# A change to a kernel

A Trainium2 kernel in Tile for eight cores. Each change is traced through the code before it is run; then its result is given, and at the end why.

## The inputs

From the reference program:

~~~python
kernel_name = 'mk_adaln_d1_jaxref_r8_0d9c51'
~~~

The reference program's inputs, by name, type and shape, before any split over the cores:

~~~text
L0_attn_x: bfloat16 [2, 1024, 256]
L0_attn_Wq: bfloat16 [256, 256]
L0_attn_bq: bfloat16 [256]
L0_attn_Wk: bfloat16 [256, 256]
L0_attn_bk: bfloat16 [256]
L0_attn_Wv: bfloat16 [256, 256]
L0_attn_bv: bfloat16 [256]
L0_attn_Wo: bfloat16 [256, 256]
L0_attn_bo: bfloat16 [256]
L0_ffn_gate_w: bfloat16 [32, 256]
L0_ffn_w1: bfloat16 [32, 256, 176]
L0_ffn_w2: bfloat16 [32, 176, 256]
L0_ffn_w3: bfloat16 [32, 256, 176]
L0_ffn_sw1: bfloat16 [256, 352]
L0_ffn_sw2: bfloat16 [352, 256]
L0_ffn_sw3: bfloat16 [256, 352]
L0_c: bfloat16 [2, 256]
L0_wmod: bfloat16 [256, 1536]
~~~

## The kernel

This version passes the check below.

~~~python
import numpy as np
import concourse.bass as bass
import concourse.tile as tile
from concourse import mybir
import ml_dtypes
BF = mybir.dt.bfloat16
F32 = mybir.dt.float32
ACTF = mybir.ActivationFunctionType
ALU = mybir.AluOpType
AX = mybir.AxisListType
GROUPS = [list(range(8))]
NE = 32
NI = 176
CAP = 256.0
TINY = float(np.finfo(np.float32).tiny)
def input_shard_spec():
    ax = ("core_a", "core_b", "hbm")
    return {
        "L0_attn_x": (None, ax, None),
        "L0_attn_Wq": (None, ax),
        "L0_attn_Wk": (None, ax),
        "L0_attn_Wv": (None, ax),
        "L0_attn_bq": (ax,),
        "L0_attn_bk": (ax,),
        "L0_ffn_w1": (ax, None, None),
        "L0_ffn_w3": (ax, None, None),
    }
def _tables():
    bf = ml_dtypes.bfloat16
    ratio = np.float32(2.0 ** (-8.0 / 16))
    slopes = (ratio ** np.arange(1, 17, dtype=np.float32)).astype(np.float32)
    dist = np.arange(1 - 1024, 1, dtype=np.float32)
    auxr = np.zeros((8, 7, 1024), np.float32)
    for g in range(8):
        auxr[g, 0] = 1.0
        for h in range(2):
            v = (np.float32(4.0) * slopes[2 * g + h] * dist).astype(np.float32)
            hi = v.astype(bf).astype(np.float32)
            r = v - hi
            mid = r.astype(bf).astype(np.float32)
            lo = r - mid
            auxr[g, 1 + 3 * h] = hi
            auxr[g, 2 + 3 * h] = mid
            auxr[g, 3 + 3 * h] = lo
    auxl = np.zeros((7, 128), np.float32)
    for h in range(2):
        q0, k0 = 32 * h, 64 + 32 * h
        auxl[0, q0 + 16:q0 + 19] = 1.0
        auxl[0, k0 + 19:k0 + 22] = 1.0
        auxl[1 + 3 * h, q0 + 19] = -1.0
        for i in range(3):
            auxl[1 + 3 * h + i, k0 + 16 + i] = 1.0
    cw = np.zeros((8, 2, 16), np.float32)
    for p in range(8):
        cw[p, 0, 0:8] = np.arange(8) < p
        cw[p, 1, 0:8] = 1.0
        cw[p, 1, 8:16] = np.arange(8) < p
    ident = np.eye(128, dtype=np.float32)
    neg = -30000.0
    mkk = np.tril(np.full((128, 128), neg, np.float32), -1)
    tri = np.triu(np.ones((128, 128), np.float32), 1)
    ones = np.ones((128, 128), np.float32)
    sel = np.zeros((128, 128), np.float32)
    for h in range(2):
        sel[32 * h:32 * h + 16, h] = 1.0
        sel[64 + 32 * h:64 + 32 * h + 16, 2 + h] = 1.0
    mats = np.stack([ident, mkk, ones, tri, sel, mkk.T], axis=1)
    cw = np.ascontiguousarray(np.broadcast_to(cw[:, None], (8, 128, 2, 16)))
    return auxr.astype(bf), auxl.astype(bf), cw, mats.astype(bf)
def kernel(tc, ins, outs):
    nc = tc.nc
    x = ins["L0_attn_x"]
    out = outs[0]
    auxr_np, auxl_np, cw_np, mats_np = _tables()
    auxr_d = nc.inline_tensor(auxr_np, name="auxrtab")
    auxl_d = nc.inline_tensor(auxl_np, name="auxltab")
    cw_d = nc.inline_tensor(cw_np, name="cwtab")
    negi_d = nc.inline_tensor(np.ascontiguousarray(np.broadcast_to(-np.arange(1, 33, dtype=np.float32), (128, 32))), name="negitab")
    mats_d = nc.inline_tensor(mats_np, name="matstab")
    from contextlib import ExitStack
    with ExitStack() as st:
        sb = st.enter_context(tc.sbuf_pool(name="sb", bufs=1))
        wk = st.enter_context(tc.sbuf_pool(name="wk", bufs=2))
        ps = st.enter_context(tc.psum_pool(name="ps", bufs=1))
        BANK = 2048
        def big(name):
            return ps.tile([128, 1024], F32, name=name, tag="S", bufs=3, offset=0)
        def bank(name, tag, k, bufs=1, dt=F32):
            return ps.tile([128, 512 if dt == F32 else 1024], dt, name=name, tag=tag, bufs=bufs, offset=k * BANK)
        def coll(dst, src, **kw):
            with tc.collective(replica_groups=GROUPS, shared_outs=[dst], sems=1) as cc:
                (r,) = cc.sems
                inc = cc.remote_dma_broadcast_einops(dst, src, remote_sem=r, **kw)
                cc.wait_inc(r, inc, acquire=[dst])
        wz = sb.tile([128, 512], BF, name="wz")
        nc.vector.memset(wz[:], 0.0)
        xo = sb.tile([128, 2, 256], BF, name="xo")
        nc.sync.dma_start(out=xo[:], in_=x.rearrange("b p d -> p b d"))
        c2 = sb.tile([2, 256], BF, name="c2")
        nc.scalar.dma_start(out=c2[:], in_=ins["L0_c"][:, :])
        mats = sb.tile([128, 6, 128], BF, name="mats")
        nc.sync.dma_start(out=mats[:], in_=mats_d[:, :, :])
        ident, mkk, ones, tri, sel, mkq = [mats[:, i, :] for i in range(6)]
        wmod = sb.tile([128, 2, 1536], BF, name="wmod")
        wmsrc = ins["L0_wmod"].rearrange("(j p) m -> p j m", p=128)
        nc.sync.dma_start(out=wmod[:, :, 0:512], in_=wmsrc[:, :, 0:512])
        auxl = sb.tile([128, 128], BF, name="auxl")
        nc.vector.memset(auxl[:], 0.0)
        brow = sb.tile([1, 2, 32], BF, name="brow")
        wqkv = sb.tile([128, 3, 2, 32], BF, name="wqkv")
        for i, n in enumerate(["Wq", "Wk", "Wv"]):
            nc.sync.dma_start(out=wqkv[:, i], in_=ins["L0_attn_" + n].rearrange("(j p) m -> p j m", p=128))
        for i, n in enumerate(["bq", "bk"]):
            nc.sync.dma_start(out=brow[:, i, :], in_=ins["L0_attn_" + n].rearrange("(o m) -> o m", o=1))
        w13m = sb.tile([128, 2, 4, 2, NI], BF, name="w13m")
        w13src = [ins["L0_ffn_" + n].rearrange("e (p j) i -> p e j i", j=2) for n in ["w1", "w3"]]
        pid = nc.sync.partition_id()
        auxr = sb.tile([128, 1024], BF, name="auxr")
        nc.vector.memset(auxr[:], 0.0)
        nc.sync.dma_start(out=auxr[0:7, :], in_=auxr_d[bass.ds(pid, 1), :, :].rearrange("g p t -> p (g t)"))
        wo = sb.tile([128, 2, 256], BF, name="wo")
        bvc = sb.tile([128, 2], BF, name="bvc")
        bor = sb.tile([1, 256], BF, name="bor")
        gw = sb.tile([32, 256], BF, name="gw")
        cwt = sb.tile([128, 2, 16], F32, name="cwt")
        negi = sb.tile([128, 32], F32, name="negi")
        def load_small(_):
            return [
                nc.sync.dma_start(out=w13m[:, 1], in_=w13src[1]),
                nc.sync.dma_start(out=wmod[:, :, 512:1536], in_=wmsrc[:, :, 512:1536]),
                nc.sync.dma_start(out=wo[:], in_=ins["L0_attn_Wo"].rearrange("(j p) m -> p j m", p=128)),
                nc.sync.dma_start(out=bvc[:], in_=ins["L0_attn_bv"].rearrange("(j p) -> p j", p=128)),
                nc.sync.dma_start(out=bor[:], in_=ins["L0_attn_bo"].rearrange("(o m) -> o m", o=1)),
                nc.sync.dma_start(out=gw[:], in_=ins["L0_ffn_gate_w"][:, :]),
                nc.sync.dma_start(out=cwt[:], in_=cw_d[bass.ds(pid, 1), :, :, :].rearrange("g p a k -> p (g a) k")),
                nc.sync.dma_start(out=negi[:], in_=negi_d[:, :]),
            ]
        w13 = [sb.tile([128, 4, 8, 352], BF, name="w13q%d" % q) for q in range(2)]
        w13o = [sb.tile([128, 4, 352], BF, name="w13o%d" % q) for q in range(2)]
        w2s = sb.tile([128, 47, 256], BF, name="w2s")
        sw13 = sb.tile([128, 2, 2, 352], BF, name="sw13")
        w2flat = ins["L0_ffn_w2"].rearrange("e i d -> (e i) d").rearrange("(p c) d -> p c d", c=44)
        def load_sw13(_):
            return [nc.sync.dma_start(out=sw13[:, wi], in_=ins["L0_ffn_" + n].rearrange("(p j) i -> p j i", j=2))
                    for wi, n in enumerate(["sw1", "sw3"])]
        def load_sw2(_):
            return [
                nc.sync.dma_start(out=w2s[:, 44:46, :], in_=ins["L0_ffn_sw2"][0:256, :].rearrange("(c p) d -> p c d", p=128)),
                nc.sync.dma_start(out=w2s[0:96, 46, :], in_=ins["L0_ffn_sw2"][256:352, :])]
        def load_w2(q):
            cs = [(0, 12)] if q == 0 else [(12, 28), (28, 44)]
            return [nc.sync.dma_start(out=w2s[:, c0:c1, :], in_=w2flat[:, c0:c1, :]) for c0, c1 in cs]
        def own_w13(q, wi, copy):
            for j in range(2):
                copy(out=w13o[q][:, 2 * wi + j, :].rearrange("p (e k c) -> p e k c", e=4, k=4),
                     in_=w13m[:, wi, :, j, :].rearrange("p e (k c) -> p e k c", k=4)[:, :, :, 22 * q:22 * q + 22])
        def send_w13(q, wi, n=1):
            coll(w13[q][:, 2 * wi:2 * wi + 2 * n], w13o[q][:, 2 * wi:2 * wi + 2 * n], repeat="R p a f -> S p a R f")
        mrk = sb.tile([1, 8], BF, name="mrk")
        def gated(slot, src, loads):
            m = nc.gpsimd.tensor_copy(out=mrk[:, slot:slot + 1], in_=src)
            for fn, i in loads:
                for d in fn(i):
                    tc.add_manual_dep(d.ins, m.ins.name, mybir.DependencyInfo(mybir.DependencyClass.Sync, mybir.DependencyReason.DATA), reason="weights behind the exchange")
        done = {}
        heap = []
        def start(t, gen):
            heap.append([t, len(heap), gen])
        def run():
            waiting = []
            now = 0.0
            while heap or waiting:
                assert heap, [w[0] for w in waiting]
                heap.sort(key=lambda e: (e[0], e[1]))
                t, i, gen = heap.pop(0)
                now = max(now, t)
                try:
                    r = next(gen)
                except StopIteration:
                    r = None
                if isinstance(r, str):
                    if r in done:
                        heap.append([now, i, gen])
                    else:
                        waiting.append((r, i, gen))
                elif r is not None:
                    heap.append([now + r, i, gen])
                for w in [w for w in waiting if w[0] in done]:
                    waiting.remove(w)
                    heap.append([now, w[1], w[2]])
        def half(name, dt=F32):
            t = bank(name, "m", 7)
            return t[:] if dt == F32 else t[:].bitcast(dt)
        def front(name, dt=F32):
            t = big(name)
            return t[:, 0:512] if dt == F32 else t[:, 0:512].bitcast(dt)
        st.enter_context(tc.manual_schedule())
        junk = sb.tile([1, 8], F32, name="junk")
        nc.vector.memset(junk[:], 0.0)
        nc.scalar.activation(junk[:], junk[:], ACTF.Tanh)
        mhalf = sb.tile([128, 8], F32, name="mhalf")
        nc.vector.memset(mhalf[:], -0.5)
        wqp = sb.tile([128, 2, 128], BF, name="wqp")
        nc.vector.memset(wqp[:], 0.0)
        vau, kz = [], []
        for b in range(2):
            v = sb.tile([128, 8, 2, 17], BF, name="vau%d" % b)
            nc.vector.memset(v[:], 1.0)
            vau.append(v)
            kz.append(sb.tile([128, 2, 1024], BF, name="kz%d" % b))
        nc.gpsimd.memset(kz[0][:], 0.0)
        th = sb.tile([2, 256], F32, name="th")
        nc.scalar.dma_start(out=auxl[0:7, :], in_=auxl_d[:, :])
        nc.scalar.activation(th[:], c2[:], ACTF.Tanh, scale=0.5)
        nc.scalar.dma_start(out=w13m[:, 0], in_=w13src[0])
        sc = sb.tile([2, 256], BF, name="sc")
        def rstd(dst, var):
            nc.vector.tensor_scalar_add(out=dst, in0=var, scalar1=1e-5)
            nc.gpsimd.tensor_tensor(out=dst, in0=dst, in1=mhalf[:, 0:dst.shape[1]], op=ALU.pow)
        def warm(n):
            pw = front("pw")
            for i in range(n):
                nc.tensor.matmul(pw, lhsT=wz[:, 0:128], rhs=wz[:], start=True, stop=True)
        stt = sb.tile([128, 2, 6], F32, name="stt")
        mv = sb.tile([128, 2, 2], F32, name="mv")
        rs = sb.tile([128, 2], F32, name="rs")
        for b in range(2):
            nc.vector.bn_stats(out=stt[:, b, :], in_=xo[:, b, :])
        for b in range(2):
            nc.vector.bn_aggr(out=mv[:, b, :], in_=stt[:, b, :])
        rstd(rs[:], mv[:, :, 1])
        nc.gpsimd.memset(kz[1][:], 0.0)
        nc.vector.scalar_tensor_tensor(out=th[:], in0=th[:], scalar=1.0, in1=c2[:], op0=ALU.add, op1=ALU.mult)
        nc.vector.tensor_scalar_mul(out=sc[:], in0=th[:], scalar1=0.5)
        warm(7)
        ptp = front("ptp", BF)
        for j in range(2):
            nc.tensor.transpose(ptp[:, 4 * j:4 * j + 2], sc[:, j * 128:(j + 1) * 128], ident[0:2, 0:2])
        scT = sb.tile([128, 2, 2], BF, name="scT")
        nc.vector.tensor_copy(out=scT[:], in_=ptp[:, 0:8].rearrange("p (j k) -> p j k", j=2)[:, :, 0:2])
        xn = sb.tile([128, 2, 256], BF, name="xn")
        for b in range(2):
            nc.vector.tensor_scalar(out=xn[:, b, :], in0=xo[:, b, :], scalar1=mv[:, b, 0:1], scalar2=rs[:, b:b + 1], op0=ALU.subtract, op1=ALU.mult)
        pm1 = front("pm1")
        for k in range(4):
            for j in range(2):
                nc.tensor.matmul(pm1[:, 2 * k:2 * k + 2], lhsT=wmod[:, j, k * 128:(k + 1) * 128], rhs=scT[:, j, :], start=j == 0, stop=j == 1)
        sac = sb.tile([128, 2, 2], F32, name="sac")
        cac = sb.tile([128, 2, 2], F32, name="cac")
        pm1v = pm1[:, 0:8].rearrange("p (k j r) -> p k j r", k=2, j=2)
        nc.vector.tensor_copy(out=sac[:], in_=pm1v[:, 0])
        nc.vector.tensor_scalar_add(out=cac[:], in0=pm1v[:, 1], scalar1=1.0)
        scB = sb.tile([128, 2, 2, 128], BF, name="scB")
        for j in range(2):
            nc.gpsimd.tensor_copy(out=scB[:, j], in_=scT[:, j, :].unsqueeze(2).to_broadcast([128, 2, 128]))
        hTall = []
        for b in range(2):
            pt = front("pt", BF)
            hTo = sb.tile([128, 2, 128], BF, name="hTo%d" % b)
            for j in range(2):
                nc.tensor.transpose(pt[:, j * 128:(j + 1) * 128], xn[:, b, j * 128:(j + 1) * 128], ident)
            for j in range(2):
                if b == 0:
                    nc.vector.tensor_scalar(out=hTo[:, j, :], in0=pt[:, j * 128:(j + 1) * 128], scalar1=cac[:, j, b:b + 1], scalar2=sac[:, j, b:b + 1], op0=ALU.mult, op1=ALU.add)
                else:
                    nc.scalar.activation(hTo[:, j, :], pt[:, j * 128:(j + 1) * 128], ACTF.Identity, scale=cac[:, j, b:b + 1], bias=sac[:, j, b:b + 1])
            ha = sb.tile([128, 8, 256], BF, name="hTall%d" % b)
            hTall.append((ha, hTo))
        def gather_h(b):
            ha, hTo = hTall[b]
            coll(ha[:], hTo[:].rearrange("p j t -> p (j t)"), repeat="R p f -> S p R f")
        gather_h(0)
        gated(3, hTall[1][1][0:1, 0, 0:1], [(load_small, 0)])
        gather_h(1)
        warm(6)
        for i in range(2):
            nc.vector.tensor_copy(
                out=wqp[:, :, 64 * i:64 * i + 64].rearrange("p j (h r) -> p j h r", h=2)[:, :, :, 0:16],
                in_=wqkv[:, i].rearrange("p j (h r) -> p j h r", h=2))
            nc.vector.tensor_copy(
                out=auxl[0:1, 64 * i:64 * i + 64].rearrange("p (h r) -> p h r", h=2)[:, :, 0:16],
                in_=brow[:, i, :].rearrange("p (h r) -> p h r", h=2))
        auxt = sb.tile([128, 1024], BF, name="auxt")
        for hf in range(2):
            cs = slice(hf * 512, hf * 512 + 512)
            paux = big("paux")
            nc.tensor.matmul(paux[:, 0:512], lhsT=auxl[:, :], rhs=auxr[:, cs], start=True, stop=True)
            nc.scalar.copy(auxt[:, cs], paux[:, 0:512])
        gab = sb.tile([128, 2, 2, 256], F32, name="gab")
        sbc = sb.tile([128, 2, 2], F32, name="sbc")
        cbc = sb.tile([128, 2, 2], F32, name="cbc")
        gT = sb.tile([128, 2, 32], BF, name="gT")
        bvf = sb.tile([128, 2], F32, name="bvf")
        gs = sb.tile([128, 2, 256], F32, name="gs")
        g2 = sb.tile([128, 2, 256], F32, name="g2")
        def gains(gi, off):
            pg = half("pg")
            for b in range(2):
                for j in range(2):
                    nc.tensor.matmul(pg[:, b * 256:(b + 1) * 256], lhsT=scB[:, j, b], rhs=wmod[:, j, off:off + 256], start=j == 0, stop=j == 1)
            pgv = pg.rearrange("p (b d) -> p b d", b=2)
            if gi == 0:
                nc.vector.tensor_scalar_mul(out=g2[:], in0=pgv, scalar1=2.0)
                yield 1.0
            else:
                nc.scalar.activation(g2[:], pgv, ACTF.Copy, scale=2.0)
                yield "h2T1"
                yield 0.4
            nc.vector.tensor_scalar(out=gs[:], in0=g2[:], scalar1=0.0, scalar2=-0.5, op0=ALU.is_ge, op1=ALU.add)
            yield 1.0 + 0.6 * gi
            nc.vector.scalar_tensor_tensor(out=g2[:], in0=g2[:], scalar=-1.0, in1=g2[:], op0=ALU.mult, op1=ALU.max)
            yield 1.0 + 0.6 * gi
            nc.vector.scalar_tensor_tensor(out=gab[:, gi], in0=g2[:], scalar=0.5, in1=gs[:], op0=ALU.max, op1=ALU.mult)
            done["gains%d" % gi] = 1
        def mod2():
            yield from gains(0, 512)
        def mod2b():
            pm2 = half("pm2")
            for k, off in enumerate([768, 1024]):
                for jd in range(2):
                    for j in range(2):
                        nc.tensor.matmul(pm2[:, (2 * k + jd) * 2:(2 * k + jd) * 2 + 2],
                                         lhsT=wmod[:, j, off:off + 256].rearrange("p (q j) -> p j q", j=2)[:, jd, :],
                                         rhs=scT[:, j, :], start=j == 0, stop=j == 1)
            pm2v = pm2[:, 0:8].rearrange("p (k j r) -> p k j r", k=2, j=2)
            nc.vector.tensor_copy(out=sbc[:], in_=pm2v[:, 0])
            nc.vector.tensor_scalar_add(out=cbc[:], in0=pm2v[:, 1], scalar1=1.0)
            yield 0.8
            pgt = half("pgt", BF)
            for j in range(2):
                nc.tensor.transpose(pgt[:, j * 32:(j + 1) * 32], gw[:, :].rearrange("e (q j) -> e j q", j=2)[:, j, :], ident[0:32, 0:32])
            nc.vector.tensor_copy(out=gT[:], in_=pgt[:, 0:64].rearrange("p (j e) -> p j e", j=2))
            yield 0.8
            nc.vector.tensor_copy(out=bvf[:], in_=bvc[:])
            done["mod2"] = 1
        def mod3():
            yield "exp1"
            yield 0.05
            yield from gains(1, 1280)
        ENG = [mybir.EngineType.PE, mybir.EngineType.Activation, mybir.EngineType.DVE]
        qT = [sb.tile([128, 1024], BF, name="qk%d" % b) for b in range(2)]
        kT = kz
        sq = [sb.tile([128, 1024], BF, name="sq%d" % b) for b in range(2)]
        oks = [sb.tile([1, 1], mybir.dt.int32, name="ok%d" % b) for b in range(2)]
        def qkv(b):
            ha = hTall[b][0]
            pqks = []
            for hf in range(2):
                cs = slice(hf * 512, hf * 512 + 512)
                pqk = half("pqk") if b else front("pqk") if hf == 0 else bank("pqk", "pctx", 6)[:]
                if b == 0:
                    nc.tensor.matmul(pqk, lhsT=auxl[:, :], rhs=auxr[:, cs], start=True, stop=False)
                for j in range(2):
                    nc.tensor.matmul(pqk.rearrange("p (r t) -> p r t", r=4), lhsT=wqp[:, j, :],
                                     rhs=ha[:, 4 * hf:4 * hf + 4, j * 128:(j + 1) * 128], start=b == 1 and j == 0, stop=j == 1)
                if b == 0:
                    nc.vector.tensor_copy(out=qT[b][:, cs], in_=pqk)
                    nc.scalar.copy(kT[b][0:32, 0, cs], pqk[64:96, :])
                    pqks.append(pqk)
                else:
                    nc.vector.tensor_tensor(out=qT[b][:, cs], in0=pqk, in1=auxt[:, cs], op=ALU.add)
                yield 0.7
            if b == 0:
                for hf in range(2):
                    cs = slice(hf * 512, hf * 512 + 512)
                    nc.vector.tensor_copy(out=kT[b][32:64, 1, cs], in_=pqks[hf][96:128, :])
            else:
                for h in range(2):
                    nc.gpsimd.tensor_copy(out=kT[b][32 * h:32 * h + 32, h, :], in_=qT[b][64 + 32 * h:96 + 32 * h, :])
            pv = half("pv")
            for t in range(8):
                for j in range(2):
                    nc.tensor.matmul(pv[:, t * 32:(t + 1) * 32], lhsT=ha[:, t, j * 128:(j + 1) * 128], rhs=wqkv[:, 2, j], start=j == 0, stop=j == 1)
            nc.vector.tensor_copy(out=vau[b][:, :, :, 0:16], in_=pv[:, 0:256].rearrange("p (t h r) -> p t h r", t=8, h=2))
            done["qkv%d" % b] = 1
        def scores_ok(b):
            yield "qkv%d" % b
            nc.vector.tensor_tensor(out=sq[b][:], in0=qT[b][:], in1=qT[b][:], op=ALU.mult)
            yield 1.2
            pn = half("pn")
            for t in range(8):
                nc.tensor.matmul(pn[:, t * 4:t * 4 + 4], lhsT=sq[b][:, t * 128:(t + 1) * 128], rhs=sel[:, 0:4], start=True, stop=True)
            mx = sb.tile([128, 2], BF, name="mx%d" % b)
            nc.vector.tensor_reduce(out=mx[:], in_=pn[:, 0:32].rearrange("p (t w h) -> p w t h", w=2, h=2), axis=AX.XY, op=ALU.max)
            yield 1.2
            pn = half("pn")
            for w in range(2):
                nc.tensor.matmul(pn[0:1, 128 + w * 128:256 + w * 128], lhsT=mx[:, w:w + 1], rhs=ident, start=True, stop=True)
            m1 = sb.tile([1, 2], F32, name="m1%d" % b)
            nc.vector.tensor_reduce(out=m1[:], in_=pn[0:1, 128:384].rearrange("p (w t) -> p w t", w=2), axis=AX.X, op=ALU.max)
            nc.vector.scalar_tensor_tensor(out=m1[:, 0:1], in0=m1[:, 0:1], scalar=1.0, in1=m1[:, 1:2], op0=ALU.mult, op1=ALU.mult)
            nc.vector.tensor_scalar(out=oks[b][:], in0=m1[:, 0:1], scalar1=57600.0, scalar2=None, op0=ALU.is_le)
            done["ok%d" % b] = 1
        def true_max(b, sp):
            mcol = wk.tile([128, 8, 128], BF, name="mcol", bufs=1)
            nc.vector.memset(mcol[:], 0.0)
            for h in range(2):
                for qi in range(8):
                    n = (qi + 1) * 128
                    mf = wk.tile([128, 2], F32, name="mf")
                    for c0 in range(0, n, 512):
                        w = min(512, n - c0)
                        nc.tensor.matmul(sp[:, 0:w], lhsT=qT[b][:, qi * 128:(qi + 1) * 128], rhs=kT[b][:, h, c0:c0 + w], start=True, stop=True)
                        if c0 + w == n:
                            nc.vector.tensor_tensor(out=sp[:, w - 128:w], in0=sp[:, w - 128:w], in1=mkq, op=ALU.add)
                        nc.vector.tensor_reduce(out=mf[:, c0 // 512:c0 // 512 + 1], in_=sp[:, 0:w], axis=AX.X, op=ALU.max)
                    if n > 512:
                        nc.vector.tensor_tensor(out=mf[:, 0:1], in0=mf[:, 0:1], in1=mf[:, 1:2], op=ALU.max)
                    c = 32 * h + 20
                    nc.vector.tensor_copy(out=mcol[:, qi, c:c + 1], in_=mf[:, 0:1])
                    nc.vector.tensor_tensor(out=mcol[:, qi, c + 1:c + 2], in0=mf[:, 0:1], in1=mcol[:, qi, c:c + 1], op=ALU.subtract)
            for hf in range(2):
                for t in range(4):
                    nc.tensor.matmul(sp[:, t * 128:(t + 1) * 128], lhsT=mcol[:, 4 * hf + t, :], rhs=ident, start=True, stop=True)
                hs = slice(hf * 512, hf * 512 + 512)
                nc.vector.tensor_tensor(out=qT[b][:, hs], in0=qT[b][:, hs], in1=sp[:, 0:512], op=ALU.subtract)
        def attend_true_max(b, ctx, pcs):
            sp = half("tm")
            true_max(b, sp)
            cx = wk.tile([64, 1024], BF, name="cx", bufs=1)
            nc.vector.memset(cx[:], 0.0)
            for c in range(2):
                for h in range(2):
                    for ki in range(4 * c + 4):
                        k0 = ki * 128
                        q0 = max(c * 512, k0)
                        n = c * 512 + 512 - q0
                        nc.tensor.matmul(sp[:, 0:n], lhsT=kT[b][:, h, k0:k0 + 128], rhs=qT[b][:, q0:q0 + n], start=True, stop=True)
                        if q0 == k0:
                            nc.vector.tensor_tensor(out=sp[:, 0:128], in0=sp[:, 0:128], in1=mkk, op=ALU.add)
                        p = wk.tile([128, 1024], BF, name="pTs", tag="pT%d" % (7 + ki % 2), bufs=1)
                        nc.scalar.activation(p[:, 0:n], sp[:, 0:n], ACTF.Exp, scale=0.25)
                        nc.tensor.matmul(pcs[32 * h:32 * h + 17, q0 - c * 512:512], lhsT=vau[b][:, ki, h, :], rhs=p[:, 0:n], start=ki == 0, stop=ki == 4 * c + 3)
                    nc.vector.tensor_copy(out=cx[32 * h:32 * h + 17, c * 512:c * 512 + 512], in_=pcs[32 * h:32 * h + 17, :])
            pcx = sp.bitcast(BF)
            pcxv = pcx[:, 0:512].rearrange("p (t r) -> p t r", t=8)
            for t in range(8):
                nc.tensor.transpose(pcxv[:, t, :], cx[:, t * 128:(t + 1) * 128], ident[0:64, 0:64])
            for h in range(2):
                rlf = wk.tile([128, 8], F32, name="rlf")
                nc.vector.reciprocal(out=rlf[:], in_=pcxv[:, :, 32 * h + 16])
                nc.vector.tensor_tensor(out=ctx[:, :, 16 * h:16 * h + 16], in0=pcxv[:, :, 32 * h:32 * h + 16],
                                        in1=rlf[:].unsqueeze(2).to_broadcast([128, 8, 16]), op=ALU.mult)
        ctxs = [sb.tile([128, 8, 32], BF, name="ctx%d" % b) for b in range(2)]
        COMBOS = [[(0, 0)], [(0, 1), (0, 7)], [(0, 2), (0, 6)], [(0, 3), (0, 5)], [(0, 4), (1, 4)],
                  [(1, 0)], [(1, 1), (1, 7)], [(1, 2), (1, 6)], [(1, 3), (1, 5)]]
        VALUES = [[(0, 0)], [(0, 1), (0, 7)], [(0, 2), (0, 6)], [(0, 3), (0, 5)], [(0, 4)],
                  [(1, 0), (1, 4)], [(1, 1), (1, 7)], [(1, 2), (1, 6)], [(1, 3), (1, 5)]]
        def attend(b):
            q, ctx = qT[b], ctxs[b]
            yield "qkv%d" % b
            if b:
                yield "ok1"
                okr = nc.values_load(oks[1][0:1, 0:1], engines=[mybir.EngineType.PE, mybir.EngineType.DVE])
                with tc.If(okr < 1):
                    true_max(1, half("tm"))
                yield "exp0"
            pT = {}
            pcv = []
            def scores(ci):
                sp = big("sp")
                off = 0
                for h, ki in COMBOS[ci]:
                    n = 1024 - ki * 128
                    c0 = 0
                    while c0 < n:
                        w = min(n - c0, 512 - (off + c0) % 512)
                        first = c0 == 0
                        nc.tensor.matmul(sp[:, off + c0:off + c0 + w], lhsT=kT[b][:, h, ki * 128:(ki + 1) * 128],
                                         rhs=q[:, ki * 128 + c0:ki * 128 + c0 + w], start=True, stop=not first)
                        if first:
                            nc.tensor.matmul(sp[:, off:off + 128], lhsT=ident, rhs=mkk, start=False, stop=True)
                        c0 += w
                    off += n
                p = wk.tile([128, 1024], BF, name="pT%d" % ci, tag="pT%d" % ci, bufs=1)
                nc.scalar.activation(p[:, 0:off], sp[:, 0:off], ACTF.Exp, scale=0.25)
                off = 0
                for h, ki in COMBOS[ci]:
                    pT[(h, ki)] = p[:, off:off + 1024 - ki * 128]
                    off += 1024 - ki * 128
            left = [[ki + 1 for ki in range(8)] for _ in range(2)]
            def values(h, ki):
                for qi in range(ki, 8):
                    left[h][qi] -= 1
                    nc.tensor.matmul(pcv[h][:, qi, :], lhsT=pT[(h, ki)][:, (qi - ki) * 128:(qi - ki + 1) * 128],
                                     rhs=vau[b][:, ki, h, :], start=False, stop=not any(map(sum, left)))
            for ci in range(9):
                scores(ci)
                yield 0.92
                if ci == 3:
                    if b:
                        yield "ctx0"
                    pctx = bank("pctx", "pctx", 6)
                    pcv += [pctx[:, 136 * h:136 * h + 136].rearrange("p (t r) -> p t r", t=8) for h in range(2)]
                    nc.tensor.matmul(pctx[:, 0:272], lhsT=wz[:, 0:128], rhs=wz[:, 0:272], start=True, stop=False)
                if ci > 2:
                    for h, ki in VALUES[ci - 3]:
                        values(h, ki)
            done["exp%d" % b] = 1
            for ci in (6, 7, 8):
                yield 0.1 if b else 0.9
                for h, ki in VALUES[ci]:
                    values(h, ki)
            pv4 = pctx[:, 0:272].rearrange("p (h t r) -> p t h r", h=2, t=8)
            rl = wk.tile([128, 8, 2], F32, name="rl")
            nc.vector.reciprocal(out=rl[:], in_=pv4[:, :, :, 16])
            nc.vector.tensor_tensor(out=ctx[:].rearrange("p t (h r) -> p t h r", h=2), in0=pv4[:, :, :, 0:16],
                                    in1=rl[:].unsqueeze(3).to_broadcast([128, 8, 2, 16]), op=ALU.mult)
            if b == 0:
                yield "ok0"
                yield 0.7
                okr = nc.values_load(oks[0][0:1, 0:1], engines=ENG)
                with tc.If(okr < 1):
                    attend_true_max(0, ctx, pctx)
            done["ctx%d" % b] = 1
        x1 = sb.tile([128, 2, 256], F32, name="x1")
        h2T = [sb.tile([128, 2, 128], BF, name="h2T%d" % b) for b in range(2)]
        wg = [sb.tile([128, 32], F32, name="wg%d" % b) for b in range(2)]
        wrep = [sb.tile([128, 128], BF, name="wrep%d" % b) for b in range(2)]
        cna = [sb.tile([128, 8, 32], BF, name="cna%d" % b) for b in range(2)]
        def mid(b):
            yield "ctx%d" % b
            cr = sb.tile([128, 8, 32], BF, name="cr%d" % b)
            coll(cr[:], ctxs[b][:], rearrange="R p S f -> S p R f")
            if b == 0:
                gated(0, hTall[1][0][0:1, 0, 0:1], [(load_sw13, 0)])
                send_w13(1, 0, 2)
                gated(1, hTall[1][0][0:1, 0, 0:1], [(load_sw2, 0), (load_w2, 0)])
            else:
                done["cr1"] = 1
            yield 1.6 + 1.8 * b
            cT = sb.tile([128, 256], BF, name="cT%d" % b)
            pct = half("pct", BF)
            for j in range(2):
                nc.tensor.transpose(pct[:, j * 128:(j + 1) * 128], cr[:, 4 * j:4 * j + 4, :].rearrange("p r f -> p (r f)"), ident)
            yield "mod2"
            for j in range(2):
                nc.vector.tensor_scalar_add(out=cT[:, j * 128:(j + 1) * 128], in0=pct[:, j * 128:(j + 1) * 128], scalar1=bvf[:, j:j + 1])
            yield 0.7 + 1.9 * b
            po = half("po")
            nc.tensor.matmul(po[:, 0:256], lhsT=ones[0:1, :], rhs=bor[:, :], start=True, stop=False)
            for j in range(2):
                nc.tensor.matmul(po[:, 0:256], lhsT=cT[:, j * 128:(j + 1) * 128], rhs=wo[:, j, :], start=False, stop=j == 1)
            xx = x1[:, b, :]
            nc.vector.tensor_tensor(out=xx, in0=po[:, 0:256], in1=gab[:, 0, b, :], op=ALU.mult)
            nc.vector.tensor_tensor(out=xx, in0=xx, in1=xo[:, b, :], op=ALU.add)
            stt = sb.tile([128, 6], F32, name="sttb%d" % b)
            mv = sb.tile([128, 2], F32, name="mvb%d" % b)
            rs = sb.tile([128, 1], F32, name="rsb%d" % b)
            nc.vector.bn_stats(out=stt[:], in_=xx)
            nc.vector.bn_aggr(out=mv[:], in_=stt[:])
            rstd(rs[:], mv[:, 1:2])
            done["stats%d" % b] = 1
            yield 1.9 + b
            xn2 = sb.tile([128, 2, 128], BF, name="xn2%d" % b)
            nc.vector.tensor_scalar(out=xn2[:].rearrange("p j q -> p q j"), in0=xx, scalar1=mv[:, 0:1], scalar2=rs[:], op0=ALU.subtract, op1=ALU.mult)
            yield 1.3 + 0.3 * b
            pt2 = half("pt2", BF)
            for j in range(2):
                nc.tensor.transpose(pt2[:, j * 128:(j + 1) * 128], xn2[:, j, :], ident)
            for j in range(2):
                nc.vector.tensor_scalar(out=h2T[b][:, j, :], in0=pt2[:, j * 128:(j + 1) * 128],
                                        scalar1=cbc[:, j, b:b + 1], scalar2=sbc[:, j, b:b + 1], op0=ALU.mult, op1=ALU.add)
            done["h2T%d" % b] = 1
            yield 0.9 + 0.8 * b
            plg = half("plg")
            for j in range(2):
                nc.tensor.matmul(plg[:, 0:32], lhsT=h2T[b][:, j, :], rhs=gT[:, j, :], start=j == 0, stop=j == 1)
            ew = sb.tile([128, 32], F32, name="ew%d" % b)
            mk = sb.tile([128, 32], BF, name="mk%d" % b)
            m8 = sb.tile([128, 8], F32, name="m8%d" % b)
            nm = sb.tile([128, 1], F32, name="nm%d" % b)
            ssum = sb.tile([128, 1], F32, name="ssum%d" % b)
            key = sb.tile([128, 32], F32, name="key%d" % b)
            nc.vector.tensor_reduce(out=nm[:], in_=plg[:, 0:32], axis=AX.X, op=ALU.max, negate=True)
            nc.scalar.activation(ew[:], plg[:, 0:32], ACTF.Exp, bias=nm[:], accum_out=ssum[:])
            done["ew%d" % b] = 1
            yield 1.6 * b + 0.1
            nc.vector.reciprocal(out=ssum[:], in_=ssum[:])
            nc.vector.tensor_scalar(out=ew[:], in0=ew[:], scalar1=ssum[:], scalar2=None, op0=ALU.mult)
            nc.vector.scalar_tensor_tensor(out=key[:], in0=ew[:], scalar=TINY, in1=negi[:], op0=ALU.is_lt, op1=ALU.mult)
            nc.vector.tensor_tensor(out=key[:], in0=key[:], in1=ew[:], op=ALU.add)
            nc.vector.max(out=m8[:], in_=key[:])
            nc.vector.tensor_scalar(out=mk[:], in0=key[:], scalar1=m8[:, 5:6], scalar2=None, op0=ALU.is_ge)
            yield 1.6
            pcn = half("pcn")
            nc.tensor.matmul(pcn[:, 0:32], lhsT=ones, rhs=mk[:], start=True, stop=True)
            nc.tensor.matmul(pcn[:, 32:64], lhsT=tri, rhs=mk[:], start=True, stop=True)
            cnt = sb.tile([128, 32], BF, name="cnt%d" % b)
            bas = sb.tile([128, 32], F32, name="bas%d" % b)
            bas2 = sb.tile([128, 32], F32, name="basl%d" % b)
            nc.vector.tensor_copy(out=cnt[:], in_=pcn[:, 0:32])
            nc.vector.tensor_copy(out=bas2[:], in_=pcn[:, 32:64])
            coll(cna[b][:], cnt[:], repeat="R p f -> S p R f")
            done["cna%d" % b] = 1
            nc.vector.tensor_tensor(out=wg[b][:], in0=ew[:], in1=mk[:], op=ALU.mult)
            yield 1.3 + 0.3 * b
            tmpc = sb.tile([128, 32, 8 + 8 * b], F32, name="tmpc%d" % b)
            for bb in range(b + 1):
                nc.vector.tensor_tensor(out=tmpc[:, :, 8 * bb:8 * bb + 8], in0=cna[bb][:].rearrange("p r e -> p e r"),
                                        in1=cwt[:, b, 8 * bb:8 * bb + 8].unsqueeze(1).to_broadcast([128, 32, 8]), op=ALU.mult)
            yield 0.5
            nc.vector.tensor_reduce(out=bas[:], in_=tmpc[:], axis=AX.X, op=ALU.add)
            yield 0.5
            nc.vector.tensor_tensor(out=bas[:], in0=bas2[:], in1=bas[:], op=ALU.add)
            wgb = sb.tile([128, 32, 4], BF, name="wgb%d" % b)
            nc.vector.scalar_tensor_tensor(out=wgb[:], in0=bas[:].unsqueeze(2).to_broadcast([128, 32, 4]), scalar=CAP, in1=wg[b][:].unsqueeze(2).to_broadcast([128, 32, 4]), op0=ALU.is_lt, op1=ALU.mult)
            yield 1.0 - 0.4 * b
            pwr = half("pwr")
            nc.tensor.matmul(pwr[:, 0:128], lhsT=wgb[:].rearrange("p e k -> p (e k)"), rhs=ident, start=True, stop=True)
            nc.vector.tensor_copy(out=wrep[b][:], in_=pwr[:, 0:128])
            done["wg%d" % b] = 1
        every = sb.tile([128, 2, 8, 256], BF, name="every")
        def experts(b):
            yield "h2T%d" % b
            yield "moe0" if b else "ew0"
            yield "exp1"
            slots, hid = {}, {}
            st8 = {"n": 0}
            def lhs(wi, j, c):
                if c >= 44:
                    w = min(128, 352 - (c - 44) * 128)
                    return sw13[:, wi, j, (c - 44) * 128:(c - 44) * 128 + w], w
                return w13[c // 22][:, 2 * wi + j].rearrange("p r f -> p (r f)")[:, c % 22:2816:22], 128
            def chunks(g):
                return [44, 45, 46] if g == 0 else list(range(4 * g - 4, 4 * g))
            def l1(g):
                hh = big("hh")
                for wi in range(2):
                    for i, c in enumerate(chunks(g)):
                        for j in range(2):
                            lw, w = lhs(wi, j, c)
                            nc.tensor.matmul(hh[0:w, wi * 512 + i * 128:wi * 512 + (i + 1) * 128], lhsT=lw, rhs=h2T[b][:, j, :], start=j == 0, stop=j == 1)
                sl = wk.tile([128, 512], BF, name="silu", bufs=3)
                if g == 0:
                    nc.scalar.activation(sl[:, 0:256], hh[:, 0:256], ACTF.Silu)
                    nc.scalar.activation(sl[0:96, 256:384], hh[0:96, 256:384], ACTF.Silu)
                else:
                    nc.scalar.activation(sl[:], hh[:, 0:512], ACTF.Silu)
                slots[g] = (hh, sl)
            def gate(g):
                hh, sl = slots.pop(g)
                hw = wk.tile([128, 512], BF, name="hw", bufs=12)
                hid[g] = hw
                if g == 0:
                    nc.vector.tensor_tensor(out=hw[:, 0:256], in0=hh[:, 512:768], in1=sl[:, 0:256], op=ALU.mult)
                    nc.vector.tensor_tensor(out=hw[0:96, 256:384], in0=hh[0:96, 768:896], in1=sl[0:96, 256:384], op=ALU.mult)
                else:
                    nc.vector.tensor_tensor(out=hw[:], in0=hh[:, 512:1024], in1=sl[:], op=ALU.mult)
            def route(g):
                hv = hid[g][:].rearrange("p (c t) -> p c t", c=4)
                eng = nc.gpsimd if b == 0 and g % 2 else nc.vector
                eng.tensor_tensor(out=hv, in0=hv, in1=wrep[b][:].unsqueeze(1).to_broadcast([128, 4, 128]), op=ALU.mult)
            def l2(g):
                hw = hid.pop(g)
                for i, c in enumerate(chunks(g)):
                    w = 96 if c == 46 else 128
                    nc.tensor.matmul(y[:, 0:256], lhsT=hw[0:w, i * 128:(i + 1) * 128], rhs=w2s[0:w, c, :], start=st8["n"] == 0, stop=st8["n"] == 46)
                    st8["n"] += 1
            LAG = 6 if b else 8
            y = None
            known = False
            routed = 1
            for n in range(12 + LAG):
                if n < 12:
                    l1(n)
                if n >= LAG and not known:
                    yield "wg%d" % b
                    known = True
                if 0 < n < 13:
                    gate(n - 1)
                if known:
                    for _ in range(2):
                        if routed < min(n, 12):
                            route(routed)
                            routed += 1
                if n > LAG:
                    if y is None:
                        yield "y0" if b else "ctx1"
                        y = bank("y", "pctx", 6)
                    l2(n - LAG - 1)
                if n == 11:
                    done["moe%d" % b] = 1
                yield 1.58 if LAG < n < 12 else 1.1 if n < 12 else 0.6
            l2(11)
            assert st8["n"] == 47
            yield "gains1"
            yo = wk.tile([128, 256], F32, name="yo")
            ob = wk.tile([128, 256], BF, name="ob")
            nc.vector.tensor_tensor(out=yo[:], in0=y[:, 0:256], in1=gab[:, 1, b, :], op=ALU.mult)
            nc.vector.tensor_tensor(out=ob[:], in0=yo[:], in1=x1[:, b, :], op=ALU.add)
            done["y%d" % b] = 1
            coll(every[:, b], ob[:], repeat="R p f -> S p R f")
            ov = out[b].rearrange("(r p) d -> p r d", p=128)
            nc.sync.dma_start(out=ov[:, 0:4], in_=every[:, b, 0:4, :])
            (nc.scalar if b else nc.sync).dma_start(out=ov[:, 4:8], in_=every[:, b, 4:8, :])
        def w_first():
            yield "qkv0"
            for wi in range(2):
                own_w13(0, wi, nc.vector.tensor_copy)
            send_w13(0, 0, 2)
            yield 7.0
            for wi in range(2):
                own_w13(1, wi, nc.gpsimd.tensor_copy)
            yield "cna0"
            gated(2, cna[0][0:1, 0, 0:1], [(load_w2, 1)])
        start(18.4, qkv(0))
        start(20.6, attend(0))
        start(18.0, w_first())
        start(22.4, scores_ok(0))
        start(23.0, qkv(1))
        start(22.4, scores_ok(1))
        start(25.0, attend(1))
        start(29.5, mod2())
        start(28.6, mod2b())
        start(33.5, mod3())
        start(28.0, mid(0))
        start(30.0, mid(1))
        start(30.0, experts(0))
        start(30.0, experts(1))
        run()
~~~

## The check

Each version is built for the chip and then run in the instruction-level simulator with its race detector on. The run must end, and the outputs must be finite and agree with the reference within bounds. A version can fail by a data race, a semaphore race, a deadlock, NaN or inf, wrong values, a read of memory that it has not written, or a refusal by the build. The simulator fills memory that was never written with NaN and refuses most reads of bytes that still belong to an earlier tile. Tile gives a tile its slot at its first write; tiles of one tag take their slots in the order in which the code first writes them, while other ready work may be reordered; a deadlock over slots is found when the kernel is built.

## Change 1, to the kernel above

~~~diff
--- before.py
+++ after.py
@@ -124,11 +124,13 @@
         gw = sb.tile([32, 256], BF, name="gw")
         cwt = sb.tile([128, 2, 16], F32, name="cwt")
         negi = sb.tile([128, 32], F32, name="negi")
+        nc.sync.dma_start(out=wo[:], in_=ins["L0_attn_Wo"].rearrange("(j p) m -> p j m", p=128))
+        nc.sync.dma_start(out=wmod[:, :, 512:768], in_=wmsrc[:, :, 512:768])
+        def load_mod(_):
+            return [nc.sync.dma_start(out=wmod[:, :, 768:1536], in_=wmsrc[:, :, 768:1536])]
         def load_small(_):
             return [
                 nc.sync.dma_start(out=w13m[:, 1], in_=w13src[1]),
-                nc.sync.dma_start(out=wmod[:, :, 512:1536], in_=wmsrc[:, :, 512:1536]),
-                nc.sync.dma_start(out=wo[:], in_=ins["L0_attn_Wo"].rearrange("(j p) m -> p j m", p=128)),
                 nc.sync.dma_start(out=bvc[:], in_=ins["L0_attn_bv"].rearrange("(j p) -> p j", p=128)),
                 nc.sync.dma_start(out=bor[:], in_=ins["L0_attn_bo"].rearrange("(o m) -> o m", o=1)),
                 nc.sync.dma_start(out=gw[:], in_=ins["L0_ffn_gate_w"][:, :]),
@@ -148,7 +150,7 @@
                 nc.sync.dma_start(out=w2s[:, 44:46, :], in_=ins["L0_ffn_sw2"][0:256, :].rearrange("(c p) d -> p c d", p=128)),
                 nc.sync.dma_start(out=w2s[0:96, 46, :], in_=ins["L0_ffn_sw2"][256:352, :])]
         def load_w2(q):
-            cs = [(0, 12)] if q == 0 else [(12, 28), (28, 44)]
+            cs = [(0, 12), (12, 28), (28, 44)]
             return [nc.sync.dma_start(out=w2s[:, c0:c1, :], in_=w2flat[:, c0:c1, :]) for c0, c1 in cs]
         def own_w13(q, wi, copy):
             for j in range(2):
@@ -271,7 +273,10 @@
             coll(ha[:], hTo[:].rearrange("p j t -> p (j t)"), repeat="R p f -> S p R f")
         gather_h(0)
         gated(3, hTall[1][1][0:1, 0, 0:1], [(load_small, 0)])
+        own_w13(0, 0, nc.gpsimd.tensor_copy)
         gather_h(1)
+        own_w13(0, 1, nc.gpsimd.tensor_copy)
+        send_w13(0, 0, 2)
         warm(6)
         for i in range(2):
             nc.vector.tensor_copy(
@@ -313,6 +318,8 @@
             nc.vector.scalar_tensor_tensor(out=gab[:, gi], in0=g2[:], scalar=0.5, in1=gs[:], op0=ALU.max, op1=ALU.mult)
             done["gains%d" % gi] = 1
         def mod2():
+            nc.vector.tensor_copy(out=bvf[:], in_=bvc[:])
+            done["bvf"] = 1
             yield from gains(0, 512)
         def mod2b():
             pm2 = half("pm2")
@@ -330,8 +337,6 @@
             for j in range(2):
                 nc.tensor.transpose(pgt[:, j * 32:(j + 1) * 32], gw[:, :].rearrange("e (q j) -> e j q", j=2)[:, j, :], ident[0:32, 0:32])
             nc.vector.tensor_copy(out=gT[:], in_=pgt[:, 0:64].rearrange("p (j e) -> p j e", j=2))
-            yield 0.8
-            nc.vector.tensor_copy(out=bvf[:], in_=bvc[:])
             done["mod2"] = 1
         def mod3():
             yield "exp1"
@@ -347,7 +352,7 @@
             pqks = []
             for hf in range(2):
                 cs = slice(hf * 512, hf * 512 + 512)
-                pqk = half("pqk") if b else front("pqk") if hf == 0 else bank("pqk", "pctx", 6)[:]
+                pqk = bank("pqk", "pctx", 6)[:] if hf != b else half("pqk") if b else front("pqk")
                 if b == 0:
                     nc.tensor.matmul(pqk, lhsT=auxl[:, :], rhs=auxr[:, cs], start=True, stop=False)
                 for j in range(2):
@@ -359,7 +364,9 @@
                     pqks.append(pqk)
                 else:
                     nc.vector.tensor_tensor(out=qT[b][:, cs], in0=pqk, in1=auxt[:, cs], op=ALU.add)
-                yield 0.7
+                if b == 0:
+                    yield 0.7
+            done["qk%d" % b] = 1
             if b == 0:
                 for hf in range(2):
                     cs = slice(hf * 512, hf * 512 + 512)
@@ -367,6 +374,8 @@
             else:
                 for h in range(2):
                     nc.gpsimd.tensor_copy(out=kT[b][32 * h:32 * h + 32, h, :], in_=qT[b][64 + 32 * h:96 + 32 * h, :])
+                yield "ok1"
+                yield 0.3
             pv = half("pv")
             for t in range(8):
                 for j in range(2):
@@ -374,7 +383,7 @@
             nc.vector.tensor_copy(out=vau[b][:, :, :, 0:16], in_=pv[:, 0:256].rearrange("p (t h r) -> p t h r", t=8, h=2))
             done["qkv%d" % b] = 1
         def scores_ok(b):
-            yield "qkv%d" % b
+            yield "qk%d" % b
             nc.vector.tensor_tensor(out=sq[b][:], in0=qT[b][:], in1=qT[b][:], op=ALU.mult)
             yield 1.2
             pn = half("pn")
@@ -451,6 +460,7 @@
             yield "qkv%d" % b
             if b:
                 yield "ok1"
+                yield 0.2
                 okr = nc.values_load(oks[1][0:1, 0:1], engines=[mybir.EngineType.PE, mybir.EngineType.DVE])
                 with tc.If(okr < 1):
                     true_max(1, half("tm"))
@@ -484,22 +494,24 @@
                     left[h][qi] -= 1
                     nc.tensor.matmul(pcv[h][:, qi, :], lhsT=pT[(h, ki)][:, (qi - ki) * 128:(qi - ki + 1) * 128],
                                      rhs=vau[b][:, ki, h, :], start=False, stop=not any(map(sum, left)))
+            LEAD = 4 if b else 5
+            todo = list(VALUES)
             for ci in range(9):
                 scores(ci)
-                yield 0.92
-                if ci == 3:
-                    if b:
-                        yield "ctx0"
+                yield 0.92 if b or ci > 1 else 0.02
+                if ci == LEAD:
+                    yield "ctx0" if b else "qk1"
                     pctx = bank("pctx", "pctx", 6)
                     pcv += [pctx[:, 136 * h:136 * h + 136].rearrange("p (t r) -> p t r", t=8) for h in range(2)]
                     nc.tensor.matmul(pctx[:, 0:272], lhsT=wz[:, 0:128], rhs=wz[:, 0:272], start=True, stop=False)
-                if ci > 2:
-                    for h, ki in VALUES[ci - 3]:
-                        values(h, ki)
+                if ci >= LEAD:
+                    for _ in range(2 if len(todo) > 12 - ci else 1):
+                        for h, ki in todo.pop(0):
+                            values(h, ki)
             done["exp%d" % b] = 1
-            for ci in (6, 7, 8):
+            while todo:
                 yield 0.1 if b else 0.9
-                for h, ki in VALUES[ci]:
+                for h, ki in todo.pop(0):
                     values(h, ki)
             pv4 = pctx[:, 0:272].rearrange("p (h t r) -> p t h r", h=2, t=8)
             rl = wk.tile([128, 8, 2], F32, name="rl")
@@ -520,23 +532,25 @@
         cna = [sb.tile([128, 8, 32], BF, name="cna%d" % b) for b in range(2)]
         def mid(b):
             yield "ctx%d" % b
+            if b:
+                yield "cna0"
             cr = sb.tile([128, 8, 32], BF, name="cr%d" % b)
             coll(cr[:], ctxs[b][:], rearrange="R p S f -> S p R f")
             if b == 0:
-                gated(0, hTall[1][0][0:1, 0, 0:1], [(load_sw13, 0)])
+                gated(0, hTall[1][0][0:1, 0, 0:1], [(load_mod, 0), (load_sw13, 0)])
                 send_w13(1, 0, 2)
+            else:
                 gated(1, hTall[1][0][0:1, 0, 0:1], [(load_sw2, 0), (load_w2, 0)])
-            else:
-                done["cr1"] = 1
             yield 1.6 + 1.8 * b
             cT = sb.tile([128, 256], BF, name="cT%d" % b)
+            yield "bvf"
             pct = half("pct", BF)
             for j in range(2):
                 nc.tensor.transpose(pct[:, j * 128:(j + 1) * 128], cr[:, 4 * j:4 * j + 4, :].rearrange("p r f -> p (r f)"), ident)
-            yield "mod2"
             for j in range(2):
                 nc.vector.tensor_scalar_add(out=cT[:, j * 128:(j + 1) * 128], in0=pct[:, j * 128:(j + 1) * 128], scalar1=bvf[:, j:j + 1])
             yield 0.7 + 1.9 * b
+            yield "gains0"
             po = half("po")
             nc.tensor.matmul(po[:, 0:256], lhsT=ones[0:1, :], rhs=bor[:, :], start=True, stop=False)
             for j in range(2):
@@ -552,6 +566,7 @@
             rstd(rs[:], mv[:, 1:2])
             done["stats%d" % b] = 1
             yield 1.9 + b
+            yield "mod2"
             xn2 = sb.tile([128, 2, 128], BF, name="xn2%d" % b)
             nc.vector.tensor_scalar(out=xn2[:].rearrange("p j q -> p q j"), in0=xx, scalar1=mv[:, 0:1], scalar2=rs[:], op0=ALU.subtract, op1=ALU.mult)
             yield 1.3 + 0.3 * b
@@ -657,7 +672,7 @@
                     w = 96 if c == 46 else 128
                     nc.tensor.matmul(y[:, 0:256], lhsT=hw[0:w, i * 128:(i + 1) * 128], rhs=w2s[0:w, c, :], start=st8["n"] == 0, stop=st8["n"] == 46)
                     st8["n"] += 1
-            LAG = 6 if b else 8
+            LAG = 6 if b else 9
             y = None
             known = False
             routed = 1
@@ -696,23 +711,18 @@
             (nc.scalar if b else nc.sync).dma_start(out=ov[:, 4:8], in_=every[:, b, 4:8, :])
         def w_first():
             yield "qkv0"
-            for wi in range(2):
-                own_w13(0, wi, nc.vector.tensor_copy)
-            send_w13(0, 0, 2)
             yield 7.0
             for wi in range(2):
                 own_w13(1, wi, nc.gpsimd.tensor_copy)
-            yield "cna0"
-            gated(2, cna[0][0:1, 0, 0:1], [(load_w2, 1)])
         start(18.4, qkv(0))
-        start(20.6, attend(0))
+        start(20.3, attend(0))
         start(18.0, w_first())
-        start(22.4, scores_ok(0))
-        start(23.0, qkv(1))
+        start(26.2, scores_ok(0))
+        start(22.3, qkv(1))
         start(22.4, scores_ok(1))
         start(25.0, attend(1))
-        start(29.5, mod2())
-        start(28.6, mod2b())
+        start(29.0, mod2())
+        start(32.5, mod2b())
         start(33.5, mod3())
         start(28.0, mid(0))
         start(30.0, mid(1))
~~~

### Trace

1. The hunks, in order.
   - `wo` and `wmod[:, :, 512:768]` load up front on the sync queue. `load_mod` covers `wmod[:, :, 768:1536]`, and `load_small` loses both transfers.
   - `load_w2` always loads all 44 columns.
   - `own_w13(0, ·)` moves to gpsimd around `gather_h(1)`, and `send_w13(0, 0, 2)` follows.
   - `bvf` is written in `mod2`, with `done["bvf"]`.
   - For b=1, `pqk` uses bank 6 (tag `pctx`) at hf=0 and bank 7 (tag `m`) at hf=1. `qk%d` is new, and `qkv(1)` waits for `ok1` before `pv`.
   - `scores_ok` waits on `qk`. `attend` gets `LEAD` and `todo`.
   - `mid(1)` waits for `cna0`. Weight loads move: `load_mod` to `mid(0)`, `load_sw2`/`load_w2` to `mid(1)`.
   - `mid` waits on `bvf`, `gains0` and `mod2` at new points. `LAG` becomes 9 for b=0. `w_first` shrinks and start times change.

2. Early weights. `own_w13(0, 0, ...)` reads `w13m[:, 0]`, loaded earlier by `nc.scalar.dma_start(out=w13m[:, 0]...)`. `own_w13(0, 1, ...)` reads `w13m[:, 1]`, whose load in `load_small` is written at `gated(3, ...)`, before this copy. That load waits on a gpsimd copy to `mrk` which also precedes the reading copy, so the gpsimd queue does not wait on itself. All four rows of `w13o[0]` are written before the send. The copies are bf16, SBUF to SBUF; gpsimd touches no PSUM. For q=1, `w_first` copies at about 19.8 + 7.0 = 26.8, and `mid(0)` sends after `ctx0`.

3. The generator clock. `qkv(0)` runs at 18.4, 19.1 and 19.8. `attend(0)` starts at 20.3: two steps of 0.02, then seven of 0.92, so `exp0` is at about 26.78. Its three late values end near 29.48. `scores_ok(0)` finishes at 26.2 + 2.4 = 28.6. After 0.7 more, `ctx0` falls near 30.18.

4. Is `wmod[768:1536]` read before its load is written? `mod2b` names no event and starts at 32.5, while `load_mod` is written in `mid(0)` when `ctx0` is set, near 30.18. The load comes first in program order, so the matmuls wait for it. `qk1` cannot delay `ctx0`: `qkv(1)` has no yield before `done["qk1"]` at 22.3, and `attend(0)` asks at 24.02. `gains(1, 1280)` waits for `exp1`, and `attend(1)` passes `ctx0` at ci=4 before it. `gains(0, 512)` reads only 512:768, loaded up front.

5. Bank 6. The tag's order is pqk(0), pqk(1), attend(0)'s pctx, attend(1)'s pctx, y0, y1. The last read of pqk(0), `pqks[hf][96:128, :]`, is at 19.8, before 22.3. pqk(1) is read by the vector add before `qk1`. attend(0) allocates after `yield "ctx0" if b else "qk1"`, attend(1) after `ctx0`, and y0 after `ctx1`. No older tile has a read written after its successor.

6. Bank 7. Does any holder of tag `m` cross a yield? The hf=1 `pqk` of b=1 is consumed with no yield, since the 0.7 is now for b=0 only. `pct` is taken after `yield "bvf"` and read before the next yield. `pv`, `pn`, `pm2`, `pgt`, `pg`, `po`, `pt2`, `plg`, `pcn` and `pwr` all finish inside one segment. No slot cycle arises here.

7. `ok1`. `qkv(1)` waits for `ok1`, set by `scores_ok(1)`, which waits only for `qk1`, already set. `ok1` comes at 22.4 + 2.4 = 24.8, `qkv1` near 25.1 and attend(1)'s load near 25.3. The kT copies from `qT[1]` are written before any change by `true_max(1, ...)`. No circle of names exists.

8. `todo` by hand. b=0: at ci=5, 9 > 7 pops VALUES 0 and 1; at ci=6, 7 > 6 pops 2 and 3; at ci=7, 5 > 5 fails and 4 is popped; at ci=8, 5. VALUES 6, 7, 8 remain. b=1: at ci=4, 9 > 8 pops 0 and 1; ci=5 to 8 pop 2, 3, 4, 5, leaving 6 to 8. Every popped entry has its `pT` written: VALUES[5] needs combos 5 and 4 at ci=8. `left` still reaches zero on the last entry, so `stop` is set once. The zero matmul with `start=True` still precedes all values, which the Trainium skill's account of the written-bits requires of a group's first matmul.

9. Reuse of `pT`. At `exp0` only tags 6 to 8 of b=0 are unread, and these are read by 29.48. attend(1) reaches ci=6 only after passing `ctx0` at ci=4. The conditional `pTs` tiles on tags 7 and 8 are also before `ctx0`. Order holds.

10. `w2s`. All its loads are now in `mid(1)`, after `ctx1` and `cna0`. Could `l2(0)` of experts(0) be written earlier? It runs at n=10, after `yield "wg0"`, which follows `cna0` by several yields, and after `ctx1`. If both woke at `ctx1`, index 11 (`mid(1)`) sorts before 12 (`experts(0)`), again after the `cna0` pass. The loads come first. `load_sw13` stays in `mid(0)` before `l1(0)`.

11. `LAG` 9. From n=9 two routes run per trip: 1,2; 3,4; 5,6; 7,8; 9,10; 11 at n=14. `l2(g)` runs at n=g+10, after `route(g)`; group 0 needs none. `hw` has 12 slots. experts(1) starts once n=11 is written; its gate(0) takes the twelfth slot, then b=0's gate(11) reuses tile 0's, read by `l2(0)` at n=10. b=1's gate(k) at 1.1(k+1) or later follows b=0's `l2(k)`: for k=5, no earlier than 6.6 against 3.38. Tag `S` holds at most three unread tiles (hh11, hh0', hh1'). The 47 count is untouched.

12. `mid` inputs: `bvf` before cT, `gains0` before gab, and `mod2` (sbc, cbc, gT) before h2T and plg. `gains0` lands near 32, `mod2` near 33.3. `cna0` in `mid(1)` hangs on `mid(0)` alone, which needs nothing from `mid(1)`. `gains1` reuses `g2` after `exp1`, past `gains0`. The removed `cr1` has no reader. Every core writes the collectives in the same order.

13. The riskiest access is `mod2b`'s read of `wmod` from 768 up with no named event. It is closed by `start(32.5, mod2b())` against `load_mod` written at `ctx0`, near 30.18. Nothing traced breaks; the forecast is a pass, the remaining doubt lying in collective internals that the printed lines omit.

Verdict before the run: it passes the check (chance of passing: 86 in 100).

### Result

The version passed the check.

## Why change 1 passed

A near version deadlocked:

~~~text
concourse.bass_interp.DeadlockException: Deadlock detected!
Tile pm2_1046 (needed by I-1047, InstMatmult from kernel.py::327) is waiting for a slot of tag 'm' of pool 'ps' (bufs=1); all of that tag's slots are held by pct_1026.
If the tiles on a line above must be live at the same time, raise bufs= for their tag or give some of them another tag.
If tiles on the same bytes must be live at the same time, give one of them other bytes, for example with offset= or a larger ring window.
Core 0, ins I-1048, InstMatmult from kernel.py::327 deadlocked waiting for instruction I-1047, InstMatmult from kernel.py::327 to start in instruction I-1048
[cut]
~~~

From that version to this one:

~~~diff
--- before.py
+++ after.py
@@ -319,4 +319,6 @@
             done["gains%d" % gi] = 1
         def mod2():
+            nc.vector.tensor_copy(out=bvf[:], in_=bvc[:])
+            done["bvf"] = 1
             yield from gains(0, 512)
         def mod2b():
@@ -336,6 +338,4 @@
                 nc.tensor.transpose(pgt[:, j * 32:(j + 1) * 32], gw[:, :].rearrange("e (q j) -> e j q", j=2)[:, j, :], ident[0:32, 0:32])
             nc.vector.tensor_copy(out=gT[:], in_=pgt[:, 0:64].rearrange("p (j e) -> p j e", j=2))
-            yield 0.8
-            nc.vector.tensor_copy(out=bvf[:], in_=bvc[:])
             done["mod2"] = 1
         def mod3():
@@ -544,11 +544,12 @@
             yield 1.6 + 1.8 * b
             cT = sb.tile([128, 256], BF, name="cT%d" % b)
+            yield "bvf"
             pct = half("pct", BF)
             for j in range(2):
                 nc.tensor.transpose(pct[:, j * 128:(j + 1) * 128], cr[:, 4 * j:4 * j + 4, :].rearrange("p r f -> p (r f)"), ident)
-            yield "mod2"
             for j in range(2):
                 nc.vector.tensor_scalar_add(out=cT[:, j * 128:(j + 1) * 128], in0=pct[:, j * 128:(j + 1) * 128], scalar1=bvf[:, j:j + 1])
             yield 0.7 + 1.9 * b
+            yield "gains0"
             po = half("po")
             nc.tensor.matmul(po[:, 0:256], lhsT=ones[0:1, :], rhs=bor[:, :], start=True, stop=False)
@@ -566,4 +567,5 @@
             done["stats%d" % b] = 1
             yield 1.9 + b
+            yield "mod2"
             xn2 = sb.tile([128, 2, 128], BF, name="xn2%d" % b)
             nc.vector.tensor_scalar(out=xn2[:].rearrange("p j q -> p q j"), in0=xx, scalar1=mv[:, 0:1], scalar2=rs[:], op0=ALU.subtract, op1=ALU.mult)
@@ -720,5 +722,5 @@
         start(22.4, scores_ok(1))
         start(25.0, attend(1))
-        start(30.2, mod2())
+        start(29.0, mod2())
         start(32.5, mod2b())
         start(33.5, mod3())
~~~

Bank 7 is the place: tag `m` of pool `ps` has one slot, so a tile taken by `half(...)` must not have its last reader stand behind work that waits for the next `half(...)` tile. The code and the message give this rule.

In `mid(0)`, `yield "bvf"` now stands before `pct = half("pct", BF)`. Both transposes and both `tensor_scalar_add` reads follow without a yield. `bvf` is written at the head of `mod2()`, from 29.0, while `pct` is taken near 30.18 + 1.6 = 31.78. `yield "gains0"` and the later `yield "mod2"` come when no `m` tile is held.

The near version took `pct`, transposed, then stopped at `yield "mod2"`. That event came from `mod2b()`, started at 32.5, whose first act is to write `pm2` in the same tag. The message names this pair: `pm2_1046` waits for the slot held by `pct_1026`. The add that frees `pct` is written only after `done["mod2"]`, behind the vector copies of `pm2` and the `bvf` copy it reads, so the cycle closes while building and nothing reaches a chip.

The starting kernel also held `pct` across `yield "mod2"`; there `start(28.6, mod2b())` set the event at 28.6 + 0.8 + 0.8 = 30.2, likely before `pct` was taken.

The trace in hindsight. The forecast was right. Step 6 decided it: it asks whether any holder of tag `m` crosses a yield and closes `pct` with `yield "bvf"` placed before it. Step 12 completes that by finding `bvf`, `gains0` and `mod2` before their readers. The recounted times hold: 26.78, 29.48, 30.18, 32 for `gains0`, 33.3 for `mod2`, as do the `todo` pops and the bound 6.6 against 3.38. Step 13 ranks the `wmod` read as riskiest, while the near run broke at `pct`. Its doubt about collective internals rested on lines not printed; the pass settles it for the simulator only.

To carry over. When an event wait is moved or its producer is delayed in code that hand-orders generators, check whether a tile of a one-slot tag is held across that wait, and whether the producer first writes a tile of the same tag.
